# A change to a kernel

A Trainium2 kernel in raw Bass. Each change is traced through the code before it is run; then its result is given, and at the end why.

## The inputs

The reference program's inputs, by name, type and shape:

~~~text
x: float32 [5120, 64]
adj: float32 [5120, 5120]
L0_gnn_W_u: float32 [64, 64]
L0_gnn_diag_u: float32 [2048]
L0_gnn_par_u: float32 [2]
L0_gnn_W_i: float32 [64, 64]
L0_gnn_diag_i: float32 [3072]
L0_gnn_par_i: float32 [2]
L0_gnn_ln_gamma: float32 [64]
L0_gnn_ln_beta: float32 [64]
L1_gnn_W: float32 [64, 64]
L1_gnn_Theta: float32 [64, 64]
L1_gnn_Wq: float32 [64, 64]
L1_gnn_bq: float32 [64]
L1_gnn_Wv: float32 [64, 64]
L1_gnn_bv: float32 [64]
~~~

## The kernel

This version passes the check below. Parts that the changes do not touch are left out, as marked.

~~~python
import math
from contextlib import ExitStack
import concourse.bass as bass
from concourse import mybir
def adjacency_layers_kernel(nc, x, adj, w_ui, diag, par, gamma, beta,
                            w_qv, w_q, theta, b_q, b_v, out):
    f32 = mybir.dt.float32
    bf16 = mybir.dt.bfloat16
    i32 = mybir.dt.int32
    ALU = mybir.AluOpType
    ACT = mybir.ActivationFunctionType
    X = mybir.AxisListType.X
    P = 128
    N, D = x.shape
    T = N // P
    USER_TILES = 2048 // P
    CH = 512
    LN_EPS = 1e-5
    DEG_EPS = 1e-6
    SCALE = float(D) ** -0.5
    ROUNDS = 2
    THETA = [0.000244 + (1.0 - math.exp(-0.1 * it)) * (0.0003 - 0.000244) for it in range(ROUNDS)]
    CB = 512
    NB = N // CB
    KB = CB // 32
    UT = 2
    UPB = T // UT
    UNITS = NB * UPB
    SLOTS = 23
    SLOT = UT * CB
    ROUND_TILES = (16, 16, 8)
    ROUND_FIRST = (0, 16, 32)
    RPB = len(ROUND_TILES)
    NR = NB * RPB
    TURNED = KB * 16 * 32
    GT = 8
    LGROUPS = T // GT
    BOUND = 0.2
    assert math.exp(BOUND + 0.01) < THETA[0] * (N - math.sqrt(N * NB) * BOUND) and THETA[0] <= min(THETA)
    LIMIT = BOUND * BOUND
    BANKS = N // (2 * CH)
    HALF = N // 2
    RING = 4
    QUADS = 4
    QCOLS = N // QUADS
    BLOCKS = QCOLS // 32
    CUTS = 4
    BPT = BLOCKS // CUTS
    GROUP = 512
    GROUPS = N // GROUP
    TPG = GROUP // P
    RSUB = GROUP // 32
    pruned = nc.dram_tensor("pruned_adjacency", [N, N], f32, kind="Internal").ap()
    ctx = ExitStack()
    with ctx:
        def sb(name, shape, dt=f32):
            return ctx.enter_context(nc.sbuf_tensor(name, shape, dt))
        def sem(name):
            return ctx.enter_context(nc.semaphore(name))
        POOLED = SLOTS * SLOT + 2 * TURNED + N
        pooled = sb("pooled", [P, POOLED])
        slots = [pooled[:, SLOT * s:SLOT * s + SLOT] for s in range(SLOTS)]
# ... lines 63 to 67 left out
        X_SLOT, LN_SLOT = 16, 0
        x_all = pooled[:, SLOT * X_SLOT:SLOT * X_SLOT + T * D].rearrange("p (t d) -> p t d", d=D)
        def ln_buffer(i):
            a = SLOT * LN_SLOT + GT * D * i
            return pooled[:, a:a + GT * D].rearrange("p (t d) -> p t d", d=D)
        c_sq = [ln_buffer(0), ln_buffer(1)]
        y_sq = [ln_buffer(2), ln_buffer(3)]
        ln_t = [ln_buffer(4), ln_buffer(5)]
        ln_o = [ln_buffer(6), ln_buffer(7)]
        rows_in = sb("rows_in", [P, T, D])
        col_sum = [sb(f"col_sum{k}", [P, KB, D]) for k in range(2)]
        col_half = sb("col_half", [P, CB])
        scratch = [sb(f"scratch{k}", [P, SLOT], bf16) for k in range(2)]
        ident = sb("ident", [P, P])
        spread_cols = [sb(f"spread_cols{k}", [P, P]) for k in range(2)]
        center = sb("center", [P, 2 * D])
        mod32 = col_half[:, 0:P]
        center_t = col_half[0:D, P:2 * P]
        center_g = col_half[0:D, 2 * P:2 * P + D]
        w_ui_sb = sb("w_ui_sb", [P, 2 * D])
        diag_sb = sb("diag_sb", [P, T])
        par_sb = sb("par_sb", [P, 4])
        pp = sb("pp", [P, 2])
        gamma_sb = sb("gamma_sb", [D, 1])
        beta_sb = sb("beta_sb", [P, D])
        beta_sum = sb("beta_sum", [P, 1])
        square_sum = sb("square_sum", [P, UNITS])
        part_max = sb("part_max", [P, 1])
        all_max = sb("all_max", [P, 1])
        flag = sb("flag", [P, 1], i32)
        minus_half = sb("minus_half", [P, GT])
        inv_d = sb("inv_d", [P, TPG])
        neg_inv_d = sb("neg_inv_d", [P, TPG])
        eps_tile = sb("eps_tile", [P, TPG])
        x_sum, c_sum, var, rstd, y_sum, y_var, y_eps, x1_rstd, scale = (
            sb(f"{name}", [P, T]) for name in ("x_sum", "c_sum", "var", "rstd", "y_sum", "y_var", "y_eps",
# ... lines 104 to 122 left out
        def carve(width, parts=P):
            carved[0] += width
            return carved_from[0:parts, carved[0] - width:carved[0]]
# ... lines 126 to 144 left out
        part, neg_max, part_sum, recip, mask_tile, conn_tile = (carve(1) for _ in range(6))
        xt_all = turned[0][0:D, :]
        edge_t = turned[1][0:D, :]
        h_rows, logits = ring[0], ring[1]
        tmp = ring[2][:, 0:T * D].rearrange("p (t d) -> p t d", d=D)
        xw_all = cols
        pair = [ctx.enter_context(nc.psum_tensor(f"pair{b}", [P, 2 * CH], f32)) for b in range(4)]
        bank = [pair[b // 2][:, CH * (b % 2):CH * (b % 2) + CH] for b in range(8)]
        round_bank = bank[0:4]
        block_bank = bank[4:6]
        spread_bank = bank[6:8]
        nat_pair = [pair[2 + k][:, :].rearrange("p (t d) -> p t d", d=2 * D) for k in range(2)]
        sum_bank = [bank[5], bank[6]]
        nat_bank = [bank[0], bank[7]]
        x_loaded = [sem(f"x_loaded{k}") for k in range(LGROUPS)]
        weights_in = sem("weights_in")
        scales_in = sem("scales_in")
        norm_in = sem("norm_in")
        cleared = sem("cleared")
        ident_made = sem("ident_made")
        mod_made = sem("mod_made")
        spread_made = sem("spread_made")
        center_made = sem("center_made")
        gamma_made = sem("gamma_made")
        gamma_turned = sem("gamma_turned")
        center_kept = sem("center_kept")
        beta_steps = sem("beta_steps")
        diag_made = sem("diag_made")
        pairs_turned = sem("pairs_turned")
        pairs_copied = sem("pairs_copied")
        xw_done = sem("xw_done")
# ... lines 176 to 181 left out
        halves_turned_b = sem("block_halves_turned")
        cols_spread = sem("cols_spread")
# ... lines 184 to 203 left out
        max_found = sem("max_found")
# ... lines 205 to 246 left out
        block = ctx.enter_context(nc.Block())
        def half(h):
            return slice(D * h, D * h + D)
        def quadrant(a):
            return slice(32 * a, 32 * a + 32)
        def tiles_of_unit(v):
            first = UT * (v % UPB)
            return slice(first, first + UT)
        def round_of_tile(t):
            return 0 if t < 16 else 1 if t < 32 else 2
        def units_through(g):
            return (g // RPB) * UPB + (ROUND_FIRST[g % RPB] + ROUND_TILES[g % RPB]) // UT
        def turned_of(g):
            nt = ROUND_TILES[g % RPB]
            return turned_flat[g % 2][:, 0:KB * nt * 32].rearrange("p (b t r) -> p b t r", b=KB, t=nt)
        def h_of(j):
            at, nt = ROUND_FIRST[j] * P, ROUND_TILES[j]
            return h_sum[:, at:at + nt * P].rearrange("p (t a r) -> p a t r", a=QUADS, t=nt)
        def pair_bank(k):
            return bank[k % 2]
        def xw_bank(k, odd):
            to = (bank[2:4] if k % 2 == 0 else bank[6:8])[odd]
            return to[:, 0:GT // 2 * D].rearrange("p (t d) -> p t d", d=D)
        def group_tiles(k):
            return slice(GT * k, GT * k + GT)
        def over_row(ap):
            return ap.unsqueeze(2).to_broadcast([P, GT, D])
        def edges_may_survive(eng):
            eng.wait_ge(flag_made, 1)
            return eng.value_load(flag[0:1, 0:1], min_val=0, max_val=1)
        def turned_block(t, b):
            return turned[t][:, CH * b:CH * b + CH]
        def load_rows(sp, src, call, it):
            for s in range(RING):
                n = it * RING + s
                sp.wait_ge(rows_used, n + (call * T + 1))
                sp.dma_start(ring[s][:, :], src[bass.ds(n * P, P), :]).then_inc(rows_loaded[s], 16)
        def stage_rows(act, call, it):
            for s in range(RING):
                n = it * RING + s
                act.wait_ge(rows_used, n + (call * T + 1))
                act.copy(staged[s][:, :], rows_in[:, bass.ds(n, 1), :]).then_inc(tile_staged, 1)
        def multiply_rows(pe, call, it):
            for s in range(RING):
                n = it * RING + s
                pe.wait_ge(rows_loaded[s], (call * (T // RING) + it + 1) * 16)
                pe.wait_ge(tile_staged, n + (call * T + 1))
                for b in range(BANKS):
                    for h in range(2):
                        mm = pe.matmul(bank[b][half(h), :], staged[s][:, :],
                                       ring[s][:, HALF * h + CH * b:HALF * h + CH * b + CH],
                                       start=False, stop=False, skip_group_check=True)
                mm.then_inc(rows_used, 1)
        def clear_sums(pe):
            for b in range(BANKS):
                for h in range(2):
                    mm = pe.matmul(bank[b][half(h), :], zeros[:, 0:D], zeros[:, :],
                                   start=True, stop=False, skip_group_check=True)
        def copy_cols(act, h):
            to = cols_t.rearrange("p (b a c) -> p a b c", a=QUADS, b=BLOCKS)
            for b in range(BANKS):
                first, last = (HALF * h + b * CH) // 32, (HALF * h + (b + 1) * CH) // 32
                for a in range(2 * h, 2 * h + 2):
                    lo, hi = max(first, a * BLOCKS), min(last, (a + 1) * BLOCKS)
                    if lo < hi:
                        at = bank[b][half(h), 32 * (lo - first):32 * (hi - first)]
                        copied = act.copy(to[:, a, lo - a * BLOCKS:hi - a * BLOCKS, :],
                                          at.rearrange("p (b c) -> p b c", c=32))
            copied.then_inc(cols_copied, 1)
        def turn_cols(pe, b, to):
            for j in range(8):
                c0 = P * (8 * b + j)
                mm = pe.transpose(to[:, D * j:D * j + D], cols_t[:, c0:c0 + P], ident[half(0), half(0)])
            mm.then_inc(cols_turned, 1)
        def load_tile(sp, src, slot, g, q, signal):
            dst = ring[slot][:, :].rearrange("p (R k) -> p R k", R=RSUB)
            width = BPT * 32
            for a in range(QUADS):
                c0 = QCOLS * a + q * width
                piece_of = src[bass.ds(g * GROUP, GROUP), c0:c0 + width]
                sp.dma_start(dst[quadrant(a), :, :],
                             piece_of.rearrange("(R r) k -> r R k", r=32)).then_inc(signal, 16)
        def load_tiles(sp, src, l, it, units):
            for u in units:
                sp.wait_ge(halves_turned, (it * (2 * CUTS) + (l * GROUPS * CUTS + (u + 1))) * 2)
                load_tile(sp, src, u % RING, it * 2 + u // CUTS, u % CUTS, tiles_loaded[u % RING])
        def turn_tile(slot, to):
            tile = ring[slot][:, :].rearrange("p (R b c) -> p R b c", R=RSUB, b=BPT)
            flat = to[:, :].rearrange("p (b R r) -> p R b r", b=BPT, R=RSUB)
            for lo in (0, BPT // 2):
                nc.vector.transpose(flat[:, :, lo:lo + BPT // 2, :],
                                    tile[:, :, lo:lo + BPT // 2, :]).then_inc(halves_turned, 1)
        def turn_tiles(dve, l, it, units):
            for u in units:
                dve.wait_ge(tiles_loaded[u % RING], (it * 2 + (l * GROUPS + (u // RING + 1))) * 64)
                dve.wait_ge(tiles_used, it * (2 * CUTS) + (l * GROUPS * CUTS + (u + 1)))
                turn_tile(u % RING, turned[u % 2])
        def multiply_tile(pe, n, k, q):
            for j in range(BPT):
                if j % (BPT // 2) == 0:
                    pe.wait_ge(halves_turned, (n + RING) * 2 + (1 if j == 0 else 2))
                mm = pe.matmul(sum_bank[k][half(j % 2), :], cols[:, q * BPT + j, :],
                               turned_block(q % 2, j), start=(q == 0 and j < 2),
                               stop=(q == CUTS - 1 and j >= BPT - 2))
            mm.then_inc(tiles_used, 1)
        def close_group(pe, count, k, nat, closing):
            pe.wait_ge(sums_copied, count + 1)
            pe.wait_ge(nat_read, count + 1)
            for t in range(TPG):
                mm = pe.matmul(nat_bank[nat][:, D * t:D * t + D], sums[k][:, P * t:P * t + P],
                               closing, start=True, stop=True)
            mm.then_inc(nat_ready, 1)
        def multiply_tiles(pe, l, it, closing, units=range(2 * CUTS)):
            for u in units:
                k, q = u // CUTS, u % CUTS
                multiply_tile(pe, it * (2 * CUTS) + (l * GROUPS * CUTS + u), k, q)
                if q == CUTS - 1:
                    close_group(pe, it * 2 + (l * GROUPS + k), k, k, closing)
        def copy_sums(copy, k):
            copy(sums[k][:, :], sum_bank[k][:, :]).then_inc(sums_copied, 1)
        LN_STEPS = 6
        def sum_squares(act):
            for t in range(TPG):
                last = nc.scalar.activation(ln_y[:, t, :], ln_c[:, t, :], ACT.Square,
                                            accum_out=ln_sum[:, t:t + 1])
            last.then_inc(ln_sums, 1)
        def store_group(eng, g, src, signal):
            eng.dma_start(out.rearrange("(g t p) d -> g p t d", p=P, t=TPG)[bass.ds(g, 1)].squeeze(0),
                          src[:, :, :]).then_inc(signal, 16)
        def spread(ap):
            return ap.unsqueeze(2).to_broadcast([P, TPG, D])
        SUMS1, STEPS1 = 2, LN_STEPS
        class Steps:
            def __init__(self, pool, base):
                self.pool, self.base, self.done = pool, base, 0
            def wait(self):
                self.done += 1
                self.pool.wait_ge(ln_steps, self.base + self.done)
            def __call__(self, to, a, b, op):
                nc.gpsimd.tensor_tensor(to, a, b, op).then_inc(ln_steps, 1)
                self.wait()
        def layer_norm(pool, step, src, sums_base, dst, stored):
            pool.wait_ge(ln_sums, sums_base + 1)
            nc.gpsimd.tensor_tensor(ln_mean[:, :], ln_sum[:, :], neg_inv_d[:, :], ALU.mult).then_inc(ln_steps, 1)
            step.wait()
            step(ln_c[:, :, :], src[:, :, :], spread(ln_mean[:, :]), ALU.add)
            pool.wait_ge(ln_sums, sums_base + 2)
            step(ln_var[:, :], ln_sum[:, :], inv_d[:, :], ALU.mult)
            step(ln_var[:, :], ln_var[:, :], eps_tile[:, :], ALU.add)
            step(ln_rstd[:, :], ln_var[:, :], minus_half[:, 0:TPG], ALU.pow)
            pool.wait_ge(ln_stored, stored)
            step(dst[:, :, :], ln_c[:, :, :], spread(ln_rstd[:, :]), ALU.mult)
        STAGES = 9
        PROJECT, EDGES, ATTEND, COMPRESS, TURN_XN, PRUNE, NODES, GATHER, SCATTER = range(STAGES)
        SHARERS = 4
        CHUNKS = N // CH
        def meet(eng, l, stage):
            eng.drain().then_inc(gate, 1)
            eng.wait_ge(gate, (l * STAGES + (stage + 1)) * SHARERS)
            eng.sem_inc(passed, 1)
        def sp_score_rows(sp, l, k):
            with sp.Fori(0, T) as i:
                n = (l * 2 + k) * T + i
                sp.dma_start(h_rows[:, :], adj[bass.ds(i * P, P), :]).then_inc(h_loaded, 16)
                if k == 1:
                    sp.wait_ge(pruned_made, l * T + i + 1)
                    sp.dma_start(pruned[bass.ds(i * P, P), :], logits[:, :]).then_inc(pruned_stored, 16)
                sp.wait_ge(row_folded, n + 1)
                sp.sem_inc(passed, 1)
        def message_sp(sp):
            for dst, src in ((w_qv_sb[:, :], w_qv), (w_q_sb[:, :], w_q), (theta2[half(0), :], theta),
                             (theta2[half(1), :], theta), (b_q_sb[:, :], b_q),
                             (b_v_sb[:, :], b_v.partition_broadcast(P))):
                sp.dma_start(dst, src).then_inc(weights_loaded, 16)
            sp.wait_ge(weights_loaded, 16 * 6)
            with sp.Fori(0, ROUNDS) as l:
                meet(sp, l, PROJECT)
                meet(sp, l, EDGES)
                with sp.Fori(0, T // RING) as it:
                    load_rows(sp, adj, l * 2, it)
                meet(sp, l, ATTEND)
                sp_score_rows(sp, l, 0)
                meet(sp, l, COMPRESS)
                meet(sp, l, TURN_XN)
                meet(sp, l, PRUNE)
                sp_score_rows(sp, l, 1)
                sp.wait_ge(pruned_stored, (l + 1) * T * 16)
                sp.sem_inc(passed, 1)
                meet(sp, l, NODES)
                meet(sp, l, GATHER)
                with sp.Fori(0, T // RING) as it:
                    load_rows(sp, pruned, l * 2 + 1, it)
                meet(sp, l, SCATTER)
                with sp.Fori(0, GROUPS // 2) as it:
                    load_tiles(sp, pruned, l, it, range(2 * CUTS))
            meet(sp, ROUNDS, PROJECT)
        def pe_score_rows(pe, l, k):
            moving = edge_t if k == 0 else xt_all
            with pe.Fori(0, T) as i:
                n = (l * 2 + k) * T + i
                pe.wait_ge(row_staged, n + 1)
                for c in range(CHUNKS):
                    if c >= 4:
                        pe.wait_ge(chunk_masked, n * CHUNKS + (c - 3))
                    pe.matmul(bank[c % 4][:, :], xt_tile[:, :], moving[:, CH * c:CH * c + CH],
                              start=True, stop=True).then_inc(chunk_scored, 1)
                if k == 0:
                    pe.wait_ge(recip_ready, n + 1)
# ... lines 455 to 457 left out
                else:
                    pe.wait_ge(pruned_made, l * T + i + 1)
                    for b in range(BLOCKS):
                        for a in range(QUADS):
                            c0 = QCOLS * a + 32 * b
                            mm = pe.matmul(bank[4][32 * a:32 * a + 32, b:b + 1], logits[:, c0:c0 + 32],
                                           ones[:, 0:1], start=True, stop=True)
                mm.then_inc(row_folded, 1)
        def act_score_rows(act, l, k):
            with act.Fori(0, T) as i:
                n = (l * 2 + k) * T + i
                act.wait_ge(max_ready, n + 1)
                nc.scalar.activation(logits[:, :], logits[:, :], ACT.Exp, bias=neg_max[:, :],
                                     accum_out=part_sum[:, :]).then_inc(exp_ready, 1)
        def dve_score_rows(dve, l, k):
            with dve.Fori(0, T) as i:
# ... lines 474 to 481 left out
                dve.wait_ge(chunk_masked, (n + 1) * CHUNKS)
                nc.vector.tensor_reduce(neg_max[:, :], logits[:, :], X, ALU.max, negate=True).then_inc(max_ready, 1)
                dve.wait_ge(exp_ready, n + 1)
                nc.vector.reciprocal(recip[:, :], part_sum[:, :]).then_inc(recip_ready, 1)
# ... lines 486 to 507 left out
            def step(who, make):
                if who is engine:
                    if count[0]:
                        engine.wait_ge(node_steps, l * (COMPRESS_STEPS + NODES_STEPS) + (before + count[0]))
                    make().then_inc(node_steps, 1)
                count[0] += 1
            v, a, p = nc.vector, nc.scalar, nc.tensor
            def tiles_of(ap):
                return ap.unsqueeze(2).to_broadcast([P, T, D])
            def sum_squares_of(src, dst):
                step(v, lambda: v.tensor_tensor(tmp, src, src, ALU.mult))
                step(v, lambda: v.tensor_reduce(dst, tmp, X, ALU.add))
                step(v, lambda: v.tensor_scalar(dst, dst, 1e-16, None, ALU.max))
            def softmax_mask(z, e, mask):
                step(v, lambda: v.tensor_reduce(part[:, :], z, X, ALU.max))
                step(v, lambda: v.tensor_scalar(diagonal[:, :], ident[:, :], part[:, :], None, ALU.mult))
                step(p, lambda: p.matmul(bank[0][:, 0:P], ones[:, :], diagonal[:, :], start=True, stop=True))
                step(v, lambda: v.tensor_reduce(neg_max[:, :], bank[0][:, 0:P], X, ALU.max, negate=True))
                step(a, lambda: a.activation(e, z, ACT.Exp, bias=neg_max[:, :], accum_out=part_sum[:, :]))
                step(p, lambda: p.matmul(bank[1][:, 0:1], ones[:, :], part_sum[:, :], start=True, stop=True))
                step(v, lambda: v.reciprocal(recip[:, :], bank[1][:, 0:1]))
                step(v, lambda: v.tensor_scalar(mask, e, recip[:, :], threshold[:, :], ALU.mult, ALU.is_ge))
# ... lines 530 to 556 left out
        COMPRESS_STEPS, NODES_STEPS = 22, 19
        def pe_turn_x(pe, l, k):
            with pe.Fori(0, T) as i:
                n = (l * 2 + k) * T + i
                pe.wait_ge(x_staged, n + 1)
                pe.transpose(bank[0][:, 0:P], x_pad[:, :], ident[:, :]).then_inc(x_turned, 1)
                if k == 0:
                    pe.wait_ge(xt_ready, n + 1)
                    pe.matmul(bank[1][:, 0:2 * D], xt_tile[:, :], w_qv_sb[:, :], start=True, stop=True)
                    pe.matmul(bank[2][0:D, 0:P], w_q_sb[:, :], xt_tile[:, :],
                              start=True, stop=True).then_inc(projected, 1)
        def message_pe(pe):
            pe.sem_inc(rows_used, RING)
# ... lines 570 to 600 left out
        def act_turn_x(act, l, k):
            with act.Fori(0, T) as i:
                n = (l * 2 + k) * T + i
                act.wait_ge(x_turned, n + 1)
                if k == 0:
                    act.copy(xt_tile[:, :], bank[0][0:D, 0:P]).then_inc(xt_ready, 1)
                    act.wait_ge(projected, l * T + i + 1)
                    nc.scalar.activation(xt_all[:, bass.ds(i * P, P)], bank[2][0:D, 0:P], ACT.Identity,
                                         bias=b_q_sb[:, :]).then_inc(q_kept, 1)
                else:
                    act.copy(xt_all[:, bass.ds(i * P, P)], bank[0][0:D, 0:P]).then_inc(xt_ready, 1)
        def message_act(act):
            with act.Fori(0, ROUNDS) as l:
# ... lines 614 to 672 left out
        def message_dve(dve):
# ... lines 674 to 685 left out
            with dve.Fori(0, ROUNDS) as l:
# ... lines 687 to 711 left out
                with dve.Fori(0, GROUPS // 2) as it:
                    for k in range(2):
# ... lines 714 to 720 left out
                        nc.vector.tensor_scalar(x_cur[:, bass.ds(g * TPG, TPG), :], ln_c[:, :, :], 0.0, None,
                                                ALU.max).then_inc(msg_kept, 1)
                        dve.wait_ge(msg_kept, g + (l * GROUPS + 1))
            meet(dve, ROUNDS, PROJECT)
            nc.vector.tensor_tensor(x_cur[:, :, :], x_cur[:, :, :], x_all[:, :, :], ALU.add).then_inc(msg_added, 1)
        def message_pool(pool):
            pool.sem_inc(ln_stored, 16)
            pool.wait_ge(gate, (ROUNDS * STAGES + 1) * SHARERS)
            with pool.Fori(0, GROUPS) as g:
                step = Steps(pool, g * STEPS1)
                layer_norm(pool, step, ln_h, g * SUMS1, ln_out, (g + 1) * 16)
        @block.sync
        def _(sp):
            for k in range(LGROUPS):
                rows = x[P * GT * k:P * GT * (k + 1), :]
                sp.dma_start(x_first[:, group_tiles(k), :],
                             rows.rearrange("(t p) d -> p t d", p=P)).then_inc(x_loaded[k], 16)
            for v in range(UNITS):
                s, t0, c0 = v % SLOTS, tiles_of_unit(v).start, CB * (v // UPB)
                if v >= SLOTS:
                    sp.wait_ge(unit_used, v - SLOTS + 1)
                    sp.wait_ge(unit_scanned, v - SLOTS + 1)
                    sp.wait_ge(unit_turned, v - SLOTS + 1)
                piece_of = adj[P * t0:P * (t0 + UT), c0:c0 + CB]
                sp.dma_start(slots[s].rearrange("p (t k) -> p t k", t=UT),
                             piece_of.rearrange("(t p) k -> p t k", p=P)).then_inc(unit_loaded[s], 16)
            before_last = (NB - 1) * UPB
            assert all(v < before_last for v in range(UNITS - SLOTS, UNITS) if X_SLOT <= v % SLOTS < X_SLOT + 3)
            sp.wait_ge(unit_used, before_last)
            sp.wait_ge(unit_scanned, before_last)
            sp.wait_ge(unit_turned, before_last)
            sp.dma_start(x_all[:, :, :], x.rearrange("(t p) d -> p t d", p=P)).then_inc(x_again, 16)
            for k in range(LGROUPS):
                sp.wait_ge(out_made, k + 1)
                sp.dma_start(out[P * GT * k:P * GT * (k + 1), :].rearrange("(t p) d -> p t d", p=P),
                             ln_o[k % 2][:, :, :]).then_inc(out_stored[k % 2], 16)
            sp.wait_ge(out_stored[0], 16 * ((LGROUPS + 1) // 2))
            sp.wait_ge(out_stored[1], 16 * (LGROUPS // 2))
            with sp.If(edges_may_survive(sp) > 0):
                message_sp(sp)
        @block.gpsimd
        def _(pool):
            for tile, value in ((ident, 0.0), (mod32, 0.0), (center, 0.0), (spread_cols[0], 0.0), (spread_cols[1], 0.0),
                                (minus_half, -0.5), (inv_d, 1.0 / D), (neg_inv_d, -1.0 / D), (eps_tile, LN_EPS)):
                nc.gpsimd.memset(tile[:, :], value).then_inc(cleared, 1)
            pool.wait_ge(cleared, 9)
            nc.gpsimd.affine_select(out=ident[:, :], in_=ident[:, :], compare_op=ALU.not_equal, fill=1.0,
                                    base=0, pattern=[[-1, P]], channel_multiplier=1).then_inc(ident_made, 1)
            for i, k in enumerate(range(-3, 4)):
                if i:
                    pool.wait_ge(mod_made, i)
                nc.gpsimd.affine_select(out=mod32[:, :], in_=mod32[:, :], compare_op=ALU.not_equal, fill=1.0,
                                        base=32 * k, pattern=[[-1, P]], channel_multiplier=1).then_inc(mod_made, 1)
            pool.wait_ge(mod_made, 7)
            for q in range(QUADS):
                if q:
                    pool.wait_ge(spread_made, q)
                nc.gpsimd.tensor_copy(spread_cols[q % 2][quadrant(q), :],
                                      mod32[quadrant(q), :]).then_inc(spread_made, 1)
            pool.wait_ge(spread_made, QUADS)
            for h in range(2):
                if h:
                    pool.wait_ge(center_made, 1)
                nc.gpsimd.affine_select(out=center[:, 0:D], in_=center[:, 0:D], compare_op=ALU.not_equal, fill=1.0,
                                        base=-D * h, pattern=[[-1, D]],
                                        channel_multiplier=1).then_inc(center_made, 1)
            pool.wait_ge(center_made, 2)
            nc.gpsimd.tensor_scalar(center[:, 0:D], center[:, 0:D], -1.0 / D, None, ALU.add).then_inc(center_made, 1)
            pool.wait_ge(ident_made, 1)
            for h in range(2):
                nc.gpsimd.tensor_scalar(center_t[:, half(h)], ident[half(0), half(0)], -1.0 / D, None,
                                        ALU.add).then_inc(center_made, 1)
            pool.wait_ge(x_summed, 1)
            nc.gpsimd.tensor_scalar(x_sum[:, :], x_sum[:, :], 1.0 / D, None, ALU.mult).then_inc(x_steps, 1)
            pool.wait_ge(beta_steps, 3)
            for k in range(LGROUPS):
                xk = x_all[:, group_tiles(k), :]
                pool.wait_ge(x_steps, 1 + 3 * k)
                nc.gpsimd.tensor_tensor(xk, xk, over_row(x_sum[:, group_tiles(k)]), ALU.subtract).then_inc(x_steps, 1)
                pool.wait_ge(x_steps, 2 + 3 * k)
                nc.gpsimd.tensor_tensor(xk, xk, xk, ALU.add).then_inc(x_steps, 1)
                pool.wait_ge(x_steps, 3 + 3 * k)
                nc.gpsimd.tensor_tensor(xk, xk, beta_sb[:, :].unsqueeze(1).to_broadcast([P, GT, D]),
                                        ALU.add).then_inc(x_steps, 1)
            def root_c(k):
                pool.wait_ge(var_made, k + 1)
                nc.gpsimd.tensor_tensor(rstd[:, group_tiles(k)], var[:, group_tiles(k)], minus_half[:, :],
                                        ALU.pow).then_inc(rstd_made, 1)
            def root_y(k):
                pool.wait_ge(y_var_made, k + 1)
                nc.gpsimd.tensor_tensor(scale[:, group_tiles(k)], y_var[:, group_tiles(k)], minus_half[:, :],
                                        ALU.pow).then_inc(scale_made, 1)
            def root_x1(k):
                pool.wait_ge(y_summed, k + 1)
                nc.gpsimd.tensor_scalar(y_eps[:, group_tiles(k)], y_sum[:, group_tiles(k)], 1.0 / D, LN_EPS,
                                        ALU.mult, ALU.add).then_inc(x1_steps, 1)
                pool.wait_ge(x1_steps, 2 * k + 1)
                nc.gpsimd.tensor_tensor(x1_rstd[:, group_tiles(k)], y_eps[:, group_tiles(k)], minus_half[:, :],
                                        ALU.pow).then_inc(x1_steps, 1)
# ... lines 820 to 835 left out
        def _(act):
            act.dma_start(par_sb[:, :], par.partition_broadcast(P)).then_inc(scales_in, 16)
            act.dma_start(diag_sb[:, :], diag).then_inc(scales_in, 16)
            for h in range(2):
                act.dma_start(w_ui_sb[half(h), :], w_ui).then_inc(weights_in, 16)
            act.dma_start(gamma_sb[:, :], gamma).then_inc(norm_in, 16)
            act.dma_start(beta_sb[:, :], beta.partition_broadcast(P)).then_inc(norm_in, 16)
            for k in range(LGROUPS):
                act.wait_ge(pairs_turned, k + 1)
                act.copy(xt_pairs[:, CH * k:CH * k + CH], pair_bank(k)).then_inc(pairs_copied, 1)
            def scan(v):
                act.wait_ge(unit_loaded[v % SLOTS], 16 * (v // SLOTS + 1))
                if v >= 2:
                    act.wait_ge(unit_scanned, v - 1)
                nc.scalar.activation(scratch[v % 2][:, :], slots[v % SLOTS], ACT.Square,
                                     accum_out=square_sum[:, v:v + 1]).then_inc(unit_scanned, 1)
            def keep_cols(c):
                act.wait_ge(cols_spread, c + 1)
                if c >= 2:
                    act.wait_ge(round_done, RPB * (c - 1))
                for k in range(2):
                    kept = act.copy(col_sum[c % 2][:, :, 32 * k:32 * k + 32],
                                    spread_bank[k].rearrange("p (b i) -> p b i", b=KB))
                kept.then_inc(cols_kept, 1)
            for c in range(NB):
                for i in range(UPB):
                    scan(c * UPB + i)
                    if c == 0 and i == 15:
                        act.wait_ge(gamma_turned, 1)
                        act.copy(center[:, D:2 * D], bank[6][:, 0:D]).then_inc(center_kept, 1)
                    if c >= 1 and i == 1:
                        keep_cols(c - 1)
            keep_cols(NB - 1)
            def square_c(k):
                act.wait_ge(nat_made, k + 1)
                nc.scalar.activation(c_sq[k % 2][:, :, :], nat_pair[k % 2][:, :, 0:D],
                                     ACT.Square).then_inc(c_squared, 1)
            def square_y(k):
                act.wait_ge(y_made, k + 1)
                nc.scalar.activation(y_sq[k % 2][:, :, :], x_all[:, group_tiles(k), :],
                                     ACT.Square).then_inc(y_squared, 1)
            square_c(0)
            square_c(1)
            square_y(0)
            square_y(1)
            act.wait_ge(c_summed, 2)
            square_c(2)
            square_c(3)
            act.wait_ge(y_summed, 2)
            square_y(2)
            act.wait_ge(c_summed, 3)
            square_c(4)
            square_y(3)
            act.wait_ge(y_summed, 3)
            square_y(4)
            with act.If(edges_may_survive(act) > 0):
                message_act(act)
        @block.vector
        def _(dve):
# ... lines 895 to 914 left out
            dve.wait_ge(center_made, 5)
            nc.vector.tensor_scalar(center_g, center_t[:, 0:D], gamma_sb[:, :], None, ALU.mult).then_inc(gamma_made, 1)
            nc.vector.tensor_reduce(beta_sum[:, :], beta_sb[:, :], X, ALU.add).then_inc(beta_steps, 1)
            dve.wait_ge(beta_steps, 1)
# ... lines 919 to 922 left out
            def turn_unit(g, i):
                v = units_through(g) - ROUND_TILES[g % RPB] // UT + i
                dve.wait_ge(unit_loaded[v % SLOTS], 16 * (v // SLOTS + 1))
                if g >= 2 and i == 0:
                    dve.wait_ge(round_done, g - 1)
                to = turned_of(g)[:, :, UT * i:UT * i + UT, :].rearrange("p b t r -> p t b r")
                nc.vector.transpose(to, slots[v % SLOTS].rearrange("p (t b r) -> p t b r", t=UT, b=KB)
                                    ).then_inc(unit_turned, 1)
            def turn_half(c):
                dve.wait_ge(unit_used, UPB * (c + 1))
                if c == 0:
                    dve.wait_ge(spread_made, QUADS)
                    dve.wait_ge(gamma_turned, 1)
                else:
                    dve.wait_ge(cols_spread, c)
                nc.vector.transpose(col_half[:, :], block_bank[c % 2]).then_inc(halves_turned_b, 1)
            def add_round(g):
                j, w = g % RPB, 32 * ROUND_TILES[g % RPB]
                dve.wait_ge(round_done, g + 1)
                if g >= RPB:
                    dve.wait_ge(round_added, g - RPB + 1)
                for a in range(QUADS):
                    to = h_of(j)[:, a, :, :]
                    share = round_bank[a][:, 0:w].rearrange("p (t r) -> p t r", r=32)
                    if g < RPB:
                        added = nc.vector.tensor_copy(to, share)
                    else:
                        added = nc.vector.tensor_tensor(to, to, share, ALU.add)
                added.then_inc(round_added, 1)
            dve.wait_ge(e_made, LGROUPS)
# ... lines 953 to 956 left out
            for g in range(NR - 2):
                if g == NR - 3:
                    dve.wait_ge(x_again, 16)
                    nc.vector.tensor_reduce(x_sum[:, :], x_all[:, :, :], X, ALU.add).then_inc(x_summed, 1)
                add_round(g)
                for i in range(ROUND_TILES[(g + 2) % RPB] // UT):
                    if (g + 2) % RPB == 0 and i == 2:
                        turn_half((g + 2) // RPB)
                    turn_unit(g + 2, i)
            dve.wait_ge(unit_scanned, UNITS)
            nc.vector.tensor_reduce(part_max[:, :], square_sum[:, :], X, ALU.max).then_inc(max_found, 1)
            dve.wait_ge(max_found, 2)
            nc.vector.tensor_reduce(all_max[0:1, :], block_bank[0][0:1, 0:P], X, ALU.max).then_inc(max_found, 1)
            dve.wait_ge(max_found, 3)
            nc.vector.tensor_scalar(flag[0:1, :], all_max[0:1, :], LIMIT, None, ALU.is_ge).then_inc(flag_made, 1)
            add_round(NR - 2)
            def sum_c(k):
                dve.wait_ge(c_squared, k + 1)
                tiles = group_tiles(k)
                nc.vector.tensor_reduce(c_sum[:, tiles], c_sq[k % 2][:, :, :], X, ALU.add).then_inc(c_summed, 1)
                dve.wait_ge(c_summed, k + 1)
                nc.vector.tensor_scalar(var[:, tiles], c_sum[:, tiles], 1.0 / D, LN_EPS,
                                        ALU.mult, ALU.add).then_inc(var_made, 1)
            def make_y(k):
                tiles = group_tiles(k)
                dve.wait_ge(rstd_made, k + 1)
                nc.vector.tensor_tensor(ln_t[k % 2][:, :, :], nat_pair[k % 2][:, :, D:2 * D],
                                        over_row(rstd[:, tiles]), ALU.mult).then_inc(t_made, 1)
                dve.wait_ge(t_made, k + 1)
                dve.wait_ge(x_steps, 1 + 3 * (k + 1))
                nc.vector.tensor_tensor(x_all[:, tiles, :], x_all[:, tiles, :], ln_t[k % 2][:, :, :],
                                        ALU.add).then_inc(y_made, 1)
            def sum_y(k):
                tiles = group_tiles(k)
                dve.wait_ge(y_squared, k + 1)
                nc.vector.tensor_reduce(y_sum[:, tiles], y_sq[k % 2][:, :, :], X, ALU.add).then_inc(y_summed, 1)
                dve.wait_ge(y_summed, k + 1)
                nc.vector.tensor_scalar(y_var[:, tiles], y_sum[:, tiles], (1.0 + LN_EPS) / D, LN_EPS * LN_EPS,
                                        ALU.mult, ALU.add).then_inc(y_var_made, 1)
            def make_out(k):
                tiles = group_tiles(k)
                dve.wait_ge(scale_made, k + 1)
                if k >= 2:
                    dve.wait_ge(out_stored[k % 2], 16 * (k // 2))
                nc.vector.tensor_tensor(ln_o[k % 2][:, :, :], x_all[:, tiles, :], over_row(scale[:, tiles]),
                                        ALU.mult).then_inc(out_made, 1)
# ... lines 1003 to 1026 left out
        def _(pe):
            def turn_pairs(k):
                pe.wait_ge(x_loaded[k], 16)
                if k >= 2:
                    pe.wait_ge(pairs_copied, k - 1)
                for j in range(GT // 2):
                    t = GT * k + 2 * j
                    mm = pe.transpose(pair_bank(k)[:, P * j:P * j + P],
                                      x_first[:, t:t + 2, :].rearrange("p t d -> p (t d)"), ident[:, :])
                mm.then_inc(pairs_turned, 1)
            def multiply_x(k):
                pe.wait_ge(pairs_copied, k + 1)
                if k >= 2:
                    pe.wait_ge(e_scaled, k - 1)
                for t in range(GT * k, GT * k + GT):
                    odd, w = t % 2, 0 if t < USER_TILES else 1
                    mm = pe.matmul(xw_bank(k, odd)[:, t % GT // 2, :], xt_pairs[half(odd), P * (t // 2):P * (t // 2) + P],
                                   w_ui_sb[half(odd), D * w:D * w + D], start=True, stop=True)
                mm.then_inc(xw_done, 1)
            def multiply_unit(v):
                c, i, s = v // UPB, v % UPB, v % SLOTS
                pe.wait_ge(unit_loaded[s], 16 * (v // SLOTS + 1))
                if i == 0 and c >= 2:
                    pe.wait_ge(halves_turned_b, c - 1)
                for k in range(UT):
                    mm = pe.matmul(block_bank[c % 2][half(k), :], rows_in[:, UT * i + k, :],
                                   slots[s][:, CB * k:CB * k + CB], start=(i == 0), stop=(i == UPB - 1))
                mm.then_inc(unit_used, 1)
            def spread_block(c):
                pe.wait_ge(halves_turned_b, c + 1)
                if c == 0:
                    pe.wait_ge(center_kept, 1)
                else:
                    pe.wait_ge(cols_kept, c)
                for k in range(2):
                    mm = pe.matmul(spread_bank[k], spread_cols[k][:, :], col_half[:, :], start=True, stop=True)
                mm.then_inc(cols_spread, 1)
            def multiply_round(g):
                w, to = 32 * ROUND_TILES[g % RPB], turned_of(g)
                pe.wait_ge(unit_turned, units_through(g))
                if g % RPB == 0:
                    pe.wait_ge(cols_kept, g // RPB + 1)
                if g:
                    pe.wait_ge(round_added, g)
                for b in range(KB):
                    for a in range(QUADS):
                        mm = pe.matmul(round_bank[a][half(b % 2), 0:w],
                                       col_sum[g // RPB % 2][quadrant(a), b, :],
                                       to[quadrant(a), b, :, :].rearrange("p t r -> p (t r)"),
                                       start=(b < 2), stop=(b >= KB - 2))
                mm.then_inc(round_done, 1)
            def close_tiles(k):
                pe.wait_ge(round_added, NR - RPB + round_of_tile(GT * k) + 1)
                if k >= 2:
                    pe.wait_ge(t_made, k - 1)
                for i in range(GT):
                    t = GT * k + i
                    mm = pe.matmul(nat_pair[k % 2][:, i, :], h_sum[:, P * t:P * t + P], center[:, :],
                                   start=True, stop=True)
                mm.then_inc(nat_made, 1)
            pe.wait_ge(ident_made, 1)
            turn_pairs(0)
# ... lines 1089 to 1091 left out
            for k in range(LGROUPS):
# ... lines 1093 to 1096 left out
                pe.wait_ge(e_made, k + 1)
                for v in range(GT // UT * k, GT // UT * (k + 1)):
                    multiply_unit(v)
                if k == LGROUPS - 2:
                    pe.wait_ge(gamma_made, 1)
                    pe.matmul(bank[6][:, 0:D], center_t, center_g, start=True, stop=True).then_inc(gamma_turned, 1)
            for g in range(NR):
                c, j = g // RPB, g % RPB
                ahead = [(c + 1) * UPB + t // UT for t in range(ROUND_FIRST[j], ROUND_FIRST[j] + ROUND_TILES[j], UT)
                         if c + 1 < NB]
                first = 2 if c == 0 else 0
                if j == 0:
                    for v in ahead[:first]:
                        multiply_unit(v)
                    spread_block(c)
                for v in ahead[first if j == 0 else 0:]:
                    multiply_unit(v)
                multiply_round(g)
                if g == NR - 3:
                    pe.wait_ge(max_found, 1)
                    pe.matmul(block_bank[0][0:1, 0:P], part_max[:, :], ident[:, :],
                              start=True, stop=True).then_inc(max_found, 1)
                if g == NR - 2:
                    pe.wait_ge(flag_made, 1)
                    close_tiles(0)
                    close_tiles(1)
            for k in range(2, LGROUPS):
                close_tiles(k)
            with pe.If(edges_may_survive(pe) > 0):
                message_pe(pe)
_INS = ("x", "adj", "w_ui", "diag", "par", "gamma", "beta", "w_qv", "w_q", "theta", "b_q", "b_v")
def kernel(**inputs):
# ... lines 1129 to 1148 left out
    for name in _INS:
        v = np.ascontiguousarray(laid[name])
        arrays[f"in_{name}"] = v
        args.append(nc.dram_tensor(f"in_{name}", v.shape, mybir.dt.from_np(v.dtype), kind="ExternalInput").ap())
    shape = a["x"].shape
    args.append(nc.dram_tensor("out_0", shape, mybir.dt.from_np(a["x"].dtype), kind="ExternalOutput").ap())
# ... lines 1155 to 1158 left out
~~~

## The check

Each version is built for the chip and then run in the instruction-level simulator with its race detector on. The run must end, and the outputs must be finite and agree with the reference within bounds. A version can fail by a data race, a semaphore race, a deadlock, NaN or inf, wrong values, a read of memory that it has not written, or a refusal by the build. The simulator fills memory that was never written with NaN and refuses most reads of bytes that still belong to an earlier tile.

## Change 1, to the kernel above

~~~diff
--- before.py
+++ after.py
@@ -853,9 +853,10 @@
                 act.wait_ge(cols_spread, c + 1)
                 if c >= 2:
                     act.wait_ge(round_done, RPB * (c - 1))
-                for k in range(2):
-                    kept = act.copy(col_sum[c % 2][:, :, 32 * k:32 * k + 32],
-                                    spread_bank[k].rearrange("p (b i) -> p b i", b=KB))
+                for h in range(2):
+                    to = col_sum[c % 2][:, KB // 2 * h:KB // 2 * (h + 1), :]
+                    kept = act.copy(to.rearrange("p b (f i) -> p f b i", f=2),
+                                    spread_bank[h].rearrange("p (f b i) -> p f b i", f=2, i=32))
                 kept.then_inc(cols_kept, 1)
             for c in range(NB):
                 for i in range(UPB):
@@ -935,7 +936,7 @@
                     dve.wait_ge(gamma_turned, 1)
                 else:
                     dve.wait_ge(cols_spread, c)
-                nc.vector.transpose(col_half[:, :], block_bank[c % 2]).then_inc(halves_turned_b, 1)
+                nc.vector.transpose(col_half[:, 0:CB // 2], block_bank[c % 2][:, 0:CB // 2]).then_inc(halves_turned_b, 1)
             def add_round(g):
                 j, w = g % RPB, 32 * ROUND_TILES[g % RPB]
                 dve.wait_ge(round_done, g + 1)
@@ -1049,8 +1050,11 @@
                 if i == 0 and c >= 2:
                     pe.wait_ge(halves_turned_b, c - 1)
                 for k in range(UT):
-                    mm = pe.matmul(block_bank[c % 2][half(k), :], rows_in[:, UT * i + k, :],
-                                   slots[s][:, CB * k:CB * k + CB], start=(i == 0), stop=(i == UPB - 1))
+                    t = UT * i + k
+                    for h in range(2):
+                        at = CB * k + CB // 2 * h
+                        mm = pe.matmul(block_bank[c % 2][half(h), 0:CB // 2], rows_in[:, t, :],
+                                       slots[s][:, at:at + CB // 2], start=(t == 0), stop=(t == T - 1))
                 mm.then_inc(unit_used, 1)
             def spread_block(c):
                 pe.wait_ge(halves_turned_b, c + 1)
@@ -1058,8 +1062,10 @@
                     pe.wait_ge(center_kept, 1)
                 else:
                     pe.wait_ge(cols_kept, c)
-                for k in range(2):
-                    mm = pe.matmul(spread_bank[k], spread_cols[k][:, :], col_half[:, :], start=True, stop=True)
+                for f in range(2):
+                    for h in range(2):
+                        mm = pe.matmul(spread_bank[h][:, CB // 2 * f:CB // 2 * (f + 1)], spread_cols[f][half(h), :],
+                                       col_half[half(h), 0:CB // 2], start=True, stop=True)
                 mm.then_inc(cols_spread, 1)
             def multiply_round(g):
                 w, to = 32 * ROUND_TILES[g % RPB], turned_of(g)
~~~

### Trace

1. The diff, in order.
 - `keep_cols` (ScalarE): the two copies no longer take one 32-column half of D each. Copy h takes column blocks 8h to 8h+7 of `col_sum[c % 2]`, with all 64 features, from `spread_bank[h]` (bank 6 or 7).
 - `turn_half` (VectorE): the transpose shrinks to columns 0:256 of `block_bank[c % 2]` (bank 4 or 5) and of `col_half`.
 - `multiply_unit` (TensorE): four matmuls of 256 columns replace two of 512. The partition half now means the column half, and start/stop go by tile t.
 - `spread_block` (TensorE): four matmuls with K=64 and 256 columns replace two with K=128 and 512 columns.
 - No semaphore, wait, increment or buffer size changes.

2. `multiply_unit`, indices. `ROUND_TILES` sums to 40, so T=40, N=5120, UPB=20 and NB=10. With i=0, k=0: t=0, h=0 reads slot columns 0:256 and h=1 reads 256:512. With k=1: t=1, columns 512:768 and 768:1024. A slot is `UT * CB` = 1024 wide, so this ends exactly at its edge. For i=10, k=1, t=21. For i=19, k=1, t=39 = T-1, which sets stop. `rows_in[:, t, :]` has 40 tiles, so t stays inside. The moving slice is [128, 256] and the output [64, 256]; the shapes agree.

3. Does one start flag erase the other half's sum? The start for h=0 at t=0 writes partitions 0-63, quadrants 0 and 1; h=1 writes quadrants 2 and 3. The Trainium skill's PSUM page says that `first_mm` clears the bank only on the quadrants written, so the groups are independent. At t=1 neither half has start, and both accumulate onto bits set at t=0. The former code needed start on both k at i=0 because each k had its own half. Now k=1 adds to the same half, and `start=(t == 0)` matches that. No sum is lost.

4. Contents after t=39: `block_bank[c % 2][64h + d, j]` is the full sum over 40 tiles for feature d and column 256h + j, j in 0..255. Columns 256:512 of the bank are not written by this code. The question is whether any read through `block_bank` reaches them: `turn_half` now stops at `0:CB // 2`, and the maximum test reads only `[0:1, 0:P]`, which its own matmul writes. That closes.

5. Ordering on banks 4 and 5. `mm.then_inc(unit_used, 1)` sits on k=1, h=1, the last of four. The TensorE page states that matmuls start and complete in program order, so that count covers all four. `turn_half(c)` waits for `unit_used` at 20(c+1): 20 for c=0, 120 for c=5, 200 for c=9. Reuse at c=2 waits for `halves_turned_b` at 1, at c=9 for 8, which is the transpose of block 7 in the same bank. A slot is refilled after `unit_used`, so the later reads of the slot are covered too. All four use K=128 and hence no differing row tiles.

6. Transpose. VectorE transposes 32×32 blocks, so `col_half[32q + r, 32b + i]` = `block_bank[32q + i, 32b + r]` for b in 0..7. Quadrant q = 2h + f then holds features 32f + i of column 256h + 32b + r. Both operands are fp32 [128, 256], whole multiples of 32.

7. Aliases in `col_half`: `mod32` is columns 0:128, `center_t` 128:256, `center_g` 256:320. The write at c=0 covers the first two. It waits for `spread_made` at 4 and `gamma_turned` at 1, so the Pool reads of `mod32` and the PE read of `center_t` are over. `center_g` now survives, and the printed lines read it only in the gamma matmul. For c>=1 the wait on `cols_spread` at c protects the former block's readers, provided that the count covers all four matmuls; it is on the last one.

8. `spread_block`, values. Pool copies `mod32` into `spread_cols[q % 2][quadrant(q), :]` after clearing both matrices. `spread_cols[0]` has ones in quadrants 0 and 2, and `spread_cols[1]` in 1 and 3. For f=0, h=1 the stationary is rows 64-127 of matrix 0, with quadrant 2 set and quadrant 3 zero. The output at [m, 32b+i] is `col_half[64 + m%32, 32b+i]`: feature i, column 256 + 32b + m%32. For f=1, h=0, quadrant 1 gives feature 32+i of column 32b + m%32, at bank columns 256:512. Each quadrant 2h+f is picked exactly once. The sum over even and odd tiles that two quadrants once supplied is already made in PSUM. The zero rows multiply finite data, since both halves of `col_half` are written.

9. Row tiles. K=64 at partitions 0 and 64 makes two row tiles, which may run at once. Can they write one bank together? The skill's PSUM page warns that different row tiles must not access the same bank at the same time. The order is (f0,h0) bank 6, (f0,h1) bank 7, (f1,h0) bank 6, (f1,h1) bank 7. The bank is chosen by h, the same index that chooses the rows, so bank 6 gets only rows 0-63 and bank 7 only rows 64-127. An output of 256 fp32 is 1 KiB at byte 0 or 1024, inside one bank. Operand starts agree: `spread_cols[f][half(h), :]` and `col_half[half(h), ...]`.

10. Neighbours of those matmuls. Ahead of the spread at c=0 in bank 6 is the gamma matmul, contracted over `center_t` rows 0-63, and `center_kept` is waited for. In bank 7 the last writer printed is `xw_bank`, whose odd tiles also contract partitions 64-127, and the `e_made` waits precede. After the spread, `multiply_round` writes banks 0-3. The later `close_tiles(1)` reaches banks 6 and 7 only after `flag_made` and rounds that waited on `cols_kept`. No shared bank is left open.

11. Does the start at f=1 harm f=0? It clears the bits of bank 6 and not its data. The f=0 group already ended with stop=True and receives no further addition, so columns 0:256 keep their values.

12. `keep_cols`. For h=1: `to` is `col_sum[c % 2][:, 8:16, :]`, viewed as [128, 2, 8, 32] with steps 32, 64, 1. The source view is [128, 2, 8, 32] with steps 256, 32, 1. Thus `col_sum[p, 8h+b, 32f+i]` receives feature 32f+i of column 32(8h+b) + p%32. This is what the old copy put there. Both halves together write all 16 blocks of 64. The operands have three free dimensions, fp32, PSUM to SBUF, with the partition in dim 0; that fits the 4-D layout the SBUF page names.

13. Waits around it: `cols_spread` c+1 covers all four matmuls by ordered completion. For c>=2 `round_done` at 3(c-1) frees the `col_sum` buffer: 3 for c=2, 24 for c=9. `kept` increments on the second copy of the strict FIFO ScalarE queue. PE's next spread waits for `cols_kept` at c before overwriting banks 6 and 7, and `multiply_round` waits for c+1 at j=0. Counts per block stay at one, so no wait is starved.

14. The left-out parts of `message_pe`, `message_act`, `message_dve` and others cannot be traced. The printed message path uses neither the changed layout nor the unwritten half of `col_half`.

15. Weighing. Layout, flags and counts all close. The riskiest new access is the pair of K=64 row tiles writing banks 6 and 7, closed by `spread_bank[h]` being tied to `half(h)`. A smaller residual risk is the ScalarE copy's extra dimension. The forecast is that the version passes.

Verdict before the run: it passes the check (chance of passing: 92 in 100).

### Result

The version passed the check. It also gave the right result on a Trainium2 chip.

## Why change 1 passed

A near version failed with a data race:

~~~text
PsumBankConflict: PSUM bank conflict (core 0): Activation READ(pair2) and the earlier PE WRITE(pair2) both use PSUM bank 5, partitions 0-31, and nothing orders them: the earlier instruction is PE instruction #154 and engine Activation is only synchronized with PE instructions through #145.
Prior Instruction I-4262 :  PE Matmult wait:S[unit_loaded22]>=16 out=[dt.float32@pair2_set+768:[[1024, 64], [1, 256]]] in=[dt.float32@pooled_set+22528:[[45056, 128], [1, 256]], dt.float32@rows_in_set+256:[[2560, 128], [1, 64]]] start_tensor_calc=False stop_tensor_calc=False tile_size=(128, 64) tile_position=(0, 0) 
[cut]
~~~

From that version to this one (the hunks that bear on the fault; 7 others are left out):

~~~diff
--- before.py
+++ after.py
@@ -151,6 +152,6 @@
         bank = [pair[b // 2][:, CH * (b % 2):CH * (b % 2) + CH] for b in range(8)]
         round_bank = bank[0:4]
-        block_sum = [bank[4 + k][:, CB // 2:CB] for k in range(2)]
-        spread_bank = [bank[4 + q][:, 0:CB // 2] for q in range(QUADS)]
+        block_bank = bank[4:6]
+        spread_bank = bank[6:8]
         nat_pair = [pair[2 + k][:, :].rearrange("p (t d) -> p t d", d=2 * D) for k in range(2)]
         sum_bank = [bank[5], bank[6]]
@@ -847,7 +856,6 @@
                 for h in range(2):
                     to = col_sum[c % 2][:, KB // 2 * h:KB // 2 * (h + 1), :]
-                    both = pair[2 + h][:, :].rearrange("p (f x) -> p f x", f=2)[:, :, 0:CB // 2]
                     kept = act.copy(to.rearrange("p b (f i) -> p f b i", f=2),
-                                    both.rearrange("p f (b i) -> p f b i", i=32))
+                                    spread_bank[h].rearrange("p (f b i) -> p f b i", f=2, i=32))
                 kept.then_inc(cols_kept, 1)
             for c in range(NB):
@@ -1045,5 +1054,5 @@
                     for h in range(2):
                         at = CB * k + CB // 2 * h
-                        mm = pe.matmul(block_sum[c % 2][half(h), :], rows_in[:, t, :],
+                        mm = pe.matmul(block_bank[c % 2][half(h), 0:CB // 2], rows_in[:, t, :],
                                        slots[s][:, at:at + CB // 2], start=(t == 0), stop=(t == T - 1))
                 mm.then_inc(unit_used, 1)
@@ -1052,10 +1061,10 @@
                 if c == 0:
                     pe.wait_ge(center_kept, 1)
-                    pe.wait_ge(mod_made, 7)
                 else:
                     pe.wait_ge(cols_kept, c)
-                for q in range(QUADS):
-                    mm = pe.matmul(spread_bank[q], mod32[quadrant(q), :], col_half[quadrant(q), :],
-                                   start=True, stop=True)
+                for f in range(2):
+                    for h in range(2):
+                        mm = pe.matmul(spread_bank[h][:, CB // 2 * f:CB // 2 * (f + 1)], spread_cols[f][half(h), :],
+                                       col_half[half(h), 0:CB // 2], start=True, stop=True)
                 mm.then_inc(cols_spread, 1)
             def multiply_round(g):
~~~

The easiest break is a PSUM bank shared between ScalarE's read of one block's spread and TensorE's accumulation of the next block. `spread_block(c)` raises `cols_spread`, then the loop over `ahead` issues `multiply_unit` for block c+1 while `keep_cols(c)` may be copying. No wait separates these two, so the banks must differ. `block_bank = bank[4:6]` and `spread_bank = bank[6:8]` ensure it. TensorE returns to banks 6 and 7 in the next spread only after `pe.wait_ge(cols_kept, c)`.

The near version placed both uses in banks 4 and 5: `block_sum` in columns 256:512, and spread results of two quadrants in columns 0:256. Its `both` view made ScalarE read `pair[2 + h]`, so h=0 read banks 4 and 5. The message's write at `pair2` + 768 is bank 5, column 256. `unit_loaded22`, pooled offset 22528 = 22 × 1024 and rows offset 256 = 4 × 64 identify v=22, k=0, h=0, block 1. The reader is likely that copy for block 0. Counting back, #145 is likely the last spread matmul, if the near version issues v=20 and v=21 after its spread: they give eight more, and v=22 starts at #154. That order is not printed, and the passing version issues those two units before `spread_block(0)`. The message and the PSUM page give the rule: disjoint columns do not separate engines in one bank and quadrant.

The trace in hindsight. The forecast was right. Steps 5 and 13 carry it: `halves_turned_b` guards banks 4 and 5, and `cols_kept` guards banks 6 and 7. Step 10 is incomplete: it says "After the spread, multiply_round writes banks 0-3" and passes over the `multiply_unit` calls issued first, at c=0 from v=22 here, writing bank 5 during ScalarE's possible copy. Bank separation makes that harmless, but no step states the pair. Step 15 ranks the row tiles riskiest; step 9's bank-by-h argument agrees with the chip's right result. That result and the pass also settle the doubt about the ScalarE copy's extra dimension. Step 14 leaves the message path unseen; no step rests on a guess about it.

To carry over. When matmul outputs are re-split across PSUM halves, list for each ScalarE or VectorE read the TensorE writes issued after the semaphore that releases it. Compare them by bank and quadrant, since disjoint columns give no protection.
